# A change to a kernel

A Trainium2 kernel in raw Bass. Each change is traced through the code before it is run; then its result is given, and at the end why.

## The inputs

From the reference program:

~~~python
kernel_name = 'mk_pixart_seq_d2_seqx_r4_36a305'
~~~

The reference program's inputs, by name, type and shape:

~~~text
x: float32 [8, 256, 256]
cond_1024: float32 [8, 256]
ctx_768: float32 [8, 120, 192]
L0_xcond_ln1_w: float32 [256]
L0_xcond_ln1_b: float32 [256]
L0_xcond_g1_w: float32 [256, 256]
L0_xcond_g1_b: float32 [256]
L0_xcond_b1_w: float32 [256, 256]
L0_xcond_b1_b: float32 [256]
L0_xcond_ln2_w: float32 [256]
L0_xcond_ln2_b: float32 [256]
L0_xcond_g2_w: float32 [256, 256]
L0_xcond_g2_b: float32 [256]
L0_xcond_b2_w: float32 [256, 256]
L0_xcond_b2_b: float32 [256]
L0_xcond_sa_wq: float32 [256, 1024]
L0_xcond_sa_wkv: float32 [256, 2048]
L0_xcond_sa_wo: float32 [1024, 256]
L0_xcond_sa_bo: float32 [256]
L0_xcond_ca_lnc_w: float32 [192]
L0_xcond_ca_lnc_b: float32 [192]
L0_xcond_ca_wq: float32 [256, 1024]
L0_xcond_ca_wkv: float32 [192, 2048]
L0_xcond_ca_wo: float32 [1024, 256]
L0_xcond_ca_bo: float32 [256]
L0_xcond_ff_w1: float32 [256, 1024]
L0_xcond_ff_b1: float32 [1024]
L0_xcond_ff_w2: float32 [1024, 256]
L0_xcond_ff_b2: float32 [256]
L1_xcond_W_ada: float32 [256, 1536]
L1_xcond_b_ada: float32 [1536]
L1_xcond_W_qkv: float32 [256, 768]
L1_xcond_b_qkv: float32 [768]
L1_xcond_W_proj: float32 [256, 256]
L1_xcond_b_proj: float32 [256]
L1_xcond_W_ctx: float32 [192, 256]
L1_xcond_b_ctx: float32 [256]
L1_xcond_W_q: float32 [256, 256]
L1_xcond_W_k: float32 [256, 256]
L1_xcond_W_v: float32 [256, 256]
L1_xcond_W_out: float32 [256, 256]
L1_xcond_b_out: float32 [256]
L1_xcond_W_fc1: float32 [256, 1024]
L1_xcond_b_fc1: float32 [1024]
L1_xcond_W_fc2: float32 [1024, 256]
L1_xcond_b_fc2: float32 [256]
~~~

## The kernel

This version passes the check below. Parts that the changes do not touch are left out, as marked.

~~~python
from contextlib import ExitStack
import numpy as np
import concourse.bass as bass
from concourse import mybir
F32 = mybir.dt.float32
F16 = mybir.dt.float16
ALU = mybir.AluOpType
ACT = mybir.ActivationFunctionType
AX_X = mybir.AxisListType.X
P = 128
NB, N, D = 8, 256, 256
KD = D // P
TT = N // P
H = 16
NC, DC = 120, 192
TURNS = NB // 2
HI, LO = 0, 1
PARTS = ((HI, HI), (HI, LO), (LO, HI))
W_SCALE = 64.0
P_SCALE = 1024.0
AHEAD = 4
CHUNK = 1024
COLS = {}
def _columns():
    at = 0
    for name, c in (("ln1_w", 2), ("ln1_b", 2), ("ln2_w", 2), ("ln2_b", 2), ("g1_b", 2), ("b1_b", 2),
                    ("g2_b", 2), ("b2_b", 2), ("lnc_w", 2), ("lnc_b", 2), ("ff_b1", 8), ("b_ada", 12),
                    ("b_qk", 4), ("b_ctx", 2), ("b_fc1", 8)):
        COLS[name] = at
        at += c
    return at
NCOLS = _columns()
class Stage:
    def __init__(self, nc, ctx, index, name, kind, coef, eps, DH=0, cross=False, rope=False, gelu=None, order=0):
        self.index, self.name, self.kind, self.coef, self.eps = index, name, kind, coef, eps
        self.cross, self.rope, self.gelu, self.order = cross, rope, gelu, order
        self.att = kind == "att"
        def sem(what):
            return ctx.enter_context(nc.semaphore(f"{name}_{what}"))
        if self.att:
            self.DH = DH
            self.NK = NC if cross else N
            self.KP = NC if cross else P
            self.KT = self.NK // self.KP
            self.TH = P // DH
            self.M = H * DH // P
            self.HU = 4 if cross else 2
            self.HG = 256 // DH
            self.NG = H // self.HG
            self.UI = self.HG // self.HU
            self.U = self.NG * TT * self.UI
            self.NO = self.NG * TT
            self.NQK = self.M
            self.NV = (2 * self.KT) if DH == 64 else 1
            self.s_ready = sem("s_ready")
            self.max_ready = sem("max_ready")
            self.p_ready = sem("p_ready")
            self.pt_ready = sem("pt_ready")
            self.pt_hi = sem("pt_hi")
            self.pt_copied = sem("pt_copied")
            self.av_done = sem("av_done")
            self.rinv_ready = sem("rinv_ready")
            self.o_ready = sem("o_ready")
            self.oT_hi = sem("oT_hi")
            self.oT_done = sem("oT_done")
            self.v_hi = sem("v_hi")
            self.v_ready = sem("v_ready")
            self.vbias = DH == 16 and not cross
            if self.vbias:
                self.v_raw = sem("v_raw")
            self.qk_raw = sem("qk_raw")
            self.qk_out = sem("qk_out")
            if rope:
                self.rope_step = sem("rope_step")
            if cross:
                self.ctx_in = [sem(f"ctx_in{k}") for k in (0, 1)]
                self.chat_ready = sem("chat_ready")
                self.c_f32 = sem("c_f32")
                self.c_hi = sem("c_hi")
                self.cT_ready = sem("cT_ready")
                if rope:
                    self.ctx_stats = sem("ctx_stats")
                    self.ctx_sums = sem("ctx_sums")
                    self.ctx_veps = sem("ctx_veps")
                    self.ctx_rstd = sem("ctx_rstd")
                else:
                    self.c_raw = sem("c_raw")
        else:
            self.g_f32 = sem("g_f32")
            self.g_hi = sem("g_hi")
            self.g_ready = sem("g_ready")
    def norms(self):
        return [("next", w, 0) for w in ["LN"] + ["CN"] * self.cross + ["LX"] + ["CX"] * self.cross]
    def inputs(self):
        return [("next", w, j) for w, j in [("LNT", 0)] + [("CT", 0)] * self.cross
                + [("CP", 0)] * (self.cross and not self.rope)
                + ([("QK", j) for j in range(self.NQK)] if self.att else [])]
    def values(self):
        return [("next", "V", j) for j in range(self.NV)] if self.att else []
    def head(self, n):
        out = []
        if self.att:
            if 0 <= n - 2:
                out.append(("next", "T", n - 2))
            out += [("next", "S", n), ("next", "E", n)]
        return out
    def first_steps(self):
        out = [("next", "W", (self, c)) for c in range(self.chunks)] + self.norms() + self.inputs() + self.values()
        for n in range(AHEAD):
            out += self.head(n)
        return out
    def steps(self, nxt, heavy=None):
        split = [("own", "W", (heavy, c)) for c in range(heavy.chunks)] if heavy else []
        side = nxt.inputs() if nxt else []
        norms = nxt.norms() if nxt else []
        values = nxt.values() if nxt else []
        out = []
        if not self.att:
            half = len(norms) // 2
            out = norms[:half] + [("own", "F1", j) for j in range(2)] + norms[half:]
            out += [("own", "F1", j) for j in range(2, 4)] + side + values
            for n in range(AHEAD if nxt else 0):
                out += nxt.head(n)
            return out + [("own", "WO", 0)] + split
        due = []
        first_side = AHEAD + 2
        slots = max(1, self.U - first_side)
        for n in range(AHEAD, self.U + AHEAD):
            if n < self.U:
                out.append(("own", "S", n))
            if n - 2 < self.U:
                out.append(("own", "T", n - 2))
            if n < self.U:
                out.append(("own", "E", n))
            elif nxt:
                out += nxt.head(n - self.U)
            if n == AHEAD:
                out += norms[:len(norms) // 2]
            if n == AHEAD + 1:
                out += norms[len(norms) // 2:]
            if split and n > AHEAD:
                out.append(split.pop(0))
            if first_side <= n < self.U:
                k = n - first_side
                out += side[k * len(side) // slots:(k + 1) * len(side) // slots]
            if n >= self.U:
                k = n - self.U
                out += values[k * len(values) // AHEAD:(k + 1) * len(values) // AHEAD]
            while due and due[0][0] <= n:
                out.append(("own", "OT", due.pop(0)[1]))
            out.append(("own", "AV", n - 4))
            if (n - 4) % self.UI == self.UI - 1:
                due.append((n + 2, (n - 4) // self.UI))
        out += [("own", "OT", n) for _, n in due]
        return out + [("own", "WO", 0)] + split
JOBS = ("LNT", "CT", "CP", "QK", "V", "OT", "F1", "WO")
def count_jobs(steps):
    return sum(s[1] in JOBS for s in steps)
def build(nc, x_dram, ctx_dram, condT, cols, ropes, rows, weights, out):
    with ExitStack() as ctx:
        def sb(name, shape, dtype=F32):
            return ctx.enter_context(nc.sbuf_tensor(name, shape, dtype))
        def sem(name):
            return ctx.enter_context(nc.semaphore(name))
        stages = [
            Stage(nc, ctx, 0, "sa0", "att", 0, 1e-5, DH=64, rope=True, order=0),
            Stage(nc, ctx, 1, "ca0", "att", 0, 1e-5, DH=64, cross=True, rope=True, order=1),
            Stage(nc, ctx, 2, "ff0", "ffn", 1, 1e-5, gelu=ACT.Gelu),
            Stage(nc, ctx, 3, "sa1", "att", 2, 1e-6, DH=16, order=2),
            Stage(nc, ctx, 4, "ca1", "att", 3, 1e-6, DH=16, cross=True, order=3),
            Stage(nc, ctx, 5, "ff1", "ffn", 4, 1e-6, gelu=ACT.Gelu_apprx_tanh),
        ]
        xs = [x_dram] + [nc.dram_tensor(f"x_after_{st.name}", [NB, N, D], F32, kind="Internal").ap()
                       for st in stages[:-1]] + [out]
        coef_dram = nc.dram_tensor("coefs", [5, NB, P, 4], F32, kind="Internal").ap()
        WSIZE = 8192
        wsplit = [sb(f"wsplit{k}", [P, 2, WSIZE], F16) for k in (0, 1)]
        wload = [sb(f"wload{k}", [P, CHUNK]) for k in (0, 1)]
        chunks = []
        for st in stages:
            pieces = {}
            for src, k, n, at in weights[st.index].values():
                for kt in range(k):
                    col_, rows_ = at + kt * n, min(P, src.shape[0] - kt * P)
                    pieces.setdefault(col_ // CHUNK, []).append(
                        (col_ % CHUNK, rows_, n, src[kt * P:kt * P + rows_, :]))
            chunks.append([pieces[c] for c in sorted(pieces)])
            st.chunks = len(pieces)
        colsb = sb("colsb", [P, NCOLS])
        condsb = sb("condsb", [P, KD, NB])
        silub = sb("silub", [P, KD, NB])
        esb = sb("esb", [P, KD, NB])
        modsb = sb("modsb", [P, 20, NB])
        coefsb = sb("coefsb", [P, 5, NB, 4])
        ropesb = sb("ropesb", [P, 4, N])
        rowsb = sb("rowsb", [P, 7, D])
        ident = sb("ident", [P, P])
        headmask = sb("headmask", [P, 8])
        halfpow = sb("halfpow", [P, 2])
        epsb = sb("epsb", [P, 2, TT])
        tick = sb("tick", [P, 1])
        zero = sb("zero", [P, 1])
        bq4 = sb("bq4", [P, 2])
        xt = [sb(f"xt{k}", [P, TT, D]) for k in (0, 1)]
        xb = [sb(f"xb{k}", [P, TT, D]) for k in (0, 1)]
        yt = [sb(f"yt{k}", [P, TT, D]) for k in (0, 1)]
        coef = [sb(f"coef{k}", [P, 4]) for k in (0, 1)]
        ctxt = [sb(f"ctxt{k}", [P, DC]) for k in (0, 1)]
        chat = sb("chat", [P, DC])
        c32 = sb("c32", [P, 2, NC])
        cT = sb("cT", [P, 2, 2, NC], F16)
        cRaw = sb("cRaw", [P, 2, 2, NC], F16)
        stats = sb("stats", [P, TT, 6])
        mv = sb("mv", [P, TT, 2])
        veps = sb("veps", [P, TT])
        rstd = sb("rstd", [P, TT])
        cstats = sb("cstats", [P, 6])
        cmv = sb("cmv", [P, 2])
        cveps = sb("cveps", [P, 1])
        crstd = sb("crstd", [P, 1])
        xhat = sb("xhat", [P, TT, D])
        h32 = sb("h32", [P, KD, N])
        hT = sb("hT", [P, 2, KD, N], F16)
        qT = [sb(f"qT{k}", [P, 8, N]) for k in (0, 1)]
        kbd = [sb(f"kbd{k}", [P, H, N]) for k in (0, 1)]
        ksb = sb("ksb", [P, 2, N])
        v32 = sb("v32", [P, TT, D])
        vaug = [sb(f"vaug{k}", [P, 2, 2 * H * 65], F16) for k in (0, 1)]
        sh = [sb(f"sh{k}", [P, 2 * N]) for k in (0, 1)]
        t1 = [sb(f"t1_{k}", [P, 2 * N]) for k in (0, 1)]
        negmax = [sb(f"negmax{k}", [P, 4]) for k in (0, 1)]
# ... lines 232 to 236 left out
        def bank(name):
            return ctx.enter_context(nc.psum_tensor(name, [P, 512], F32))
# ... lines 239 to 270 left out
        def wview(st, name):
            k, n, at = weights[st.index][name][1:4]
            return wsplit[st.index % 2][:, :, at:at + k * n].rearrange("p s (k n) -> p s k n", k=k)
        def vview(t):
            st = t.st
            return vaug[t.par][:, :, 0:st.KT * H * (st.DH + 1)].rearrange("p s (t h d) -> p s t h d", t=st.KT, h=H)
        def kview(t):
            flat = kbd[t.par][:, :, :].rearrange("p h n -> p (h n)")
            return flat[:, 0:H * t.st.NK].rearrange("p (h n) -> p h n", h=H)
        class Batch:
            def __init__(self, st, i, par):
                self.st, self.i, self.par = st, i, par
                self.B = 2 * i + par
                self.G = 2 * i + (par + NB * st.index)
                self.GP = i + TURNS * st.index
        class Jobs:
            def __init__(self, i, per_turn, at):
                self.i, self.per_turn, self.at = i, per_turn, at
            def slot(self):
                j, self.at = self.at, self.at + 1
                return j % 2, self.i * (self.per_turn // 2) + j // 2, self.i * self.per_turn + j + 1
        def chunks_before(st, c):
            return sum(len(x) for x in chunks[:st.index]) + c
        def loads_before(st, c):
            g = chunks_before(st, c)
            flat = [x for stage_chunks in chunks for x in stage_chunks]
            return sum(len(x) for x in flat[g % 2:g:2])
        def walk(eng, run, enter, begin=None):
            enter(stages[0])
# ... lines 300 to 302 left out
            for s, st in enumerate(stages):
# ... lines 304 to 310 left out
                i = TURNS - 1
                nxt = stages[s + 1] if s + 1 < len(stages) else None
                run(Batch(st, i, 0), Batch(st, i, 1), Jobs(0, 0, at), st.steps(st, nxt))
                at += per
# ... lines 315 to 320 left out
        def _(sp):
# ... lines 322 to 328 left out
            def load_x(t, b):
                st = t.st
                if not (st.index == 0 and b is t.par):
                    sp.wait_ge(xhat_ready, t.G - 1)
                    sp.wait_ge(xb_ready, t.G - 1)
# ... lines 334 to 343 left out
            def store_y(t, b):
                sp.wait_ge(y_ready, t.G + 1)
                sp.dma_start(xs[t.st.index + 1][b].rearrange("(t p) d -> p t d", p=P), yt[t.par][:, :, :])\
                    .then_inc(stored[t.par], 16)
# ... lines 348 to 354 left out
            for s, st in enumerate(stages):
                nxt = stages[s + 1] if s + 1 < len(stages) else None
                with sp.Fori(0, TURNS - 1) as i:
                    for par in (0, 1):
# ... lines 359 to 364 left out
            for par in (0, 1):
                sp.wait_ge(stored[par], 16 * TURNS * len(stages) + 1)
        @block.gpsimd
        def _(pool):
# ... lines 369 to 386 left out
            def blank(st, par):
                t = Batch(st, 0, par)
                g.memset(kbd[par][:, :, :], 0.0)
                for kt in range(st.KT):
                    g.memset(vview(t)[:, HI, kt, :, st.DH], 1.0)
                    last = g.memset(vview(t)[:, LO, kt, :, st.DH], 0.0)
                last.then_inc(kv_blank, 1)
                pool.wait_ge(kv_blank, 2 * st.order + par + 1)
            def enter(st):
                if st.att:
                    if st.index:
                        pool.wait_ge(y_ready, NB * st.index - 1)
                    else:
                        pool.wait_ge(mod_mm, 1)
                    blank(st, 0)
                    if st.index == 0:
                        blank(st, 1)
            def norm_rstd(t):
                pool.wait_ge(ln_sums, t.G + 1)
                g.tensor_tensor(veps[:, :], mv[:, :, 1], epsb[:, t.st.index // 3, :], ALU.add)\
                    .then_inc(ln_veps, 1)
                pool.wait_ge(ln_veps, t.G + 1)
                g.tensor_tensor(rstd[:, :], veps[:, :], halfpow[:, :], ALU.pow).then_inc(ln_rstd, 1)
                pool.wait_ge(x_in[t.par], 32 * (t.GP + 1))
                g.tensor_tensor(xb[t.par][:, :, :], xt[t.par][:, :, :],
                                rowsb[:, t.st.index, :].unsqueeze(1).to_broadcast([P, TT, D]), ALU.add)\
                    .then_inc(xb_ready, 1)
            def ctx_norm_rstd(t):
                st = t.st
                pool.wait_ge(st.ctx_sums, t.B + 1)
                g.tensor_tensor(cveps[0:NC, :], cmv[0:NC, 1:2], epsb[0:NC, 0, 0:1], ALU.add)\
                    .then_inc(st.ctx_veps, 1)
                pool.wait_ge(st.ctx_veps, t.B + 1)
                g.tensor_tensor(crstd[0:NC, :], cveps[0:NC, :], halfpow[0:NC, 0:1], ALU.pow)\
                    .then_inc(st.ctx_rstd, 1)
            def finish_qk(t, j):
# ... lines 423 to 444 left out
                elif j == 1:
# ... lines 446 to 451 left out
                    last.then_inc(st.qk_out, 1)
            def run(own, nxt, jobs, steps):
                for whose, what, j in steps:
                    if what == "LN":
                        norm_rstd(nxt)
                    elif what == "CN" and nxt.st.rope:
                        ctx_norm_rstd(nxt)
                    elif what == "QK":
                        finish_qk(nxt, j)
                    elif what == "F1":
                        pool.wait_ge(own.st.g_f32, own.B * 4 + j + 1)
                        g.tensor_tensor(oT[:, HI, 2 * j:2 * j + 2, :].rearrange("p m n -> p (m n)"),
                                        t1[j % 2][:, :], zero[:, :].to_broadcast([P, 2 * N]), ALU.add)\
                            .then_inc(own.st.g_hi, 1)
            def begin(st):
                if st.att and st.index:
                    pool.wait_ge(y_ready, NB * st.index)
                    blank(st, 1)
            walk(pool, run, enter, begin)
        @block.scalar
        def _(act):
            a = nc.scalar
            def load_chunk(st, c):
                for col_, rows_, n, src in chunks[st.index][c]:
                    act.dma_start(wload[chunks_before(st, c) % 2][0:rows_, col_:col_ + n], src)\
                        .then_inc(w_in[chunks_before(st, c) % 2], 16)
            def begin(st):
                if st.index + 1 < len(stages):
                    nxt = stages[st.index + 1]
                    act.wait_ge(w_ready, chunks_before(nxt, 0))
                    for c in range(2):
                        load_chunk(nxt, c)
# ... lines 484 to 491 left out
            def col(name, c, rows_=P):
                return colsb[0:rows_, COLS[name] + c:COLS[name] + c + 1]
            def run(own, nxt, jobs, steps):
                    for whose, what, j in steps:
                        t = own if whose == "own" else nxt
                        st, B = t.st, t.B
                        if what in JOBS:
# ... lines 499 to 501 left out
                        if what == "W":
                            ws, c = j
                            at = chunks_before(ws, c)
                            if 1 <= c < ws.chunks - 1:
                                act.wait_ge(w_ready, at)
                                load_chunk(ws, c + 1)
                            act.wait_ge(w_in[at % 2], 16 * (loads_before(ws, c) + len(chunks[ws.index][c])))
                            a.activation(wsplit[ws.index % 2][:, HI, c * CHUNK:(c + 1) * CHUNK],
                                         wload[at % 2][:, :], ACT.Copy, scale=W_SCALE).then_inc(w_hi, 1)
                        elif what == "LNT":
                            act.wait_ge(pj_ready, count)
                            act.wait_ge(x_in[t.par], 32 * (t.GP + 1))
                            c = coef[t.par]
                            a.activation(h32[:, 0, :], pv[:, 0, :], ACT.Identity, scale=c[:, 0:1], bias=c[:, 2:3])
                            a.activation(h32[:, 1, :], pv[:, 1, :], ACT.Identity, scale=c[:, 1:2], bias=c[:, 3:4])\
                                .then_inc(h_f32, 1)
                            act.wait_ge(h_f32, t.G + 1)
                            act.sem_inc(pj_free[k], 1)
                            a.activation(hT[:, HI], h32[:, :, :], ACT.Copy).then_inc(h_hi, 1)
                        elif what in ("CT", "CP"):
                            act.wait_ge(pj_ready, count)
                            per = 1 if st.rope else 2
                            nth = B * per + (what == "CP") + 1
                            rows_ = P if what == "CP" else DC - P
                            for m, r in ((0, P), (1, rows_)):
                                src = ps[0:r, m * NC:(m + 1) * NC]
                                if what == "CP":
                                    last = a.activation(c32[0:r, m, :], src, ACT.Identity, scale=1 / W_SCALE,
                                                        bias=col("b_ctx", m))
                                elif st.rope:
                                    last = a.activation(c32[0:r, m, :], src, ACT.Identity,
                                                        scale=col("lnc_w", m, r), bias=col("lnc_b", m, r))
                                else:
                                    last = a.activation(c32[0:r, m, :], src, ACT.Copy)
                            last.then_inc(st.c_f32, 1)
                            act.wait_ge(st.c_f32, nth)
                            act.sem_inc(pj_free[k], 1)
                            dst = cT if what == "CP" or st.rope else cRaw
                            a.activation(dst[:, HI, 0, :], c32[:, 0, :], ACT.Copy)
                            a.activation(dst[0:rows_, HI, 1, :], c32[0:rows_, 1, :], ACT.Copy).then_inc(st.c_hi, 1)
                        elif what == "QK" and not st.rope:
                            act.wait_ge(pj_ready, count)
                            for m in (0, 1):
                                if j == 0:
                                    last = a.activation(qT[t.par][:, m, :], pv[:, m, :], ACT.Identity, scale=0.25 / W_SCALE,
                                                        bias=0.0 if st.cross else bq4[:, m:m + 1])
                                else:
                                    if m == 0 and not (isinstance(B, int) and B == 0):
                                        act.wait_ge(st.qk_out, B)
                                    last = a.activation(ksb[:, m, 0:st.NK], ps[:, m * st.NK:(m + 1) * st.NK],
                                                        ACT.Identity, scale=1 / W_SCALE,
                                                        bias=0.0 if st.cross else col("b_qk", 2 + m))
                            last.then_inc(st.qk_raw, 1)
                            act.wait_ge(st.qk_raw, B * 2 + j + 1)
                            act.sem_inc(pj_free[k], 1)
                        elif what == "V":
                            if st.vbias:
                                act.wait_ge(st.v_raw, B + 1)
                                for tt in range(TT):
                                    last = a.activation(vview(t)[:, HI, tt, :, 0:16],
                                                        v32[:, tt, :].rearrange("p (h d) -> p h d", h=H), ACT.Copy)
                            else:
                                act.wait_ge(pj_ready, count)
                                tt, h0, nh = (j // 2, 8 * (j % 2), 8) if st.DH == 64 else (0, 0, H)
                                last = a.activation(vview(t)[0:st.KP, HI, tt, h0:h0 + nh, 0:st.DH],
                                                    ps[0:st.KP, 0:nh * st.DH].rearrange("p (h d) -> p h d", h=nh),
                                                    ACT.Copy, scale=1 / W_SCALE)
                            last.then_inc(st.v_hi, 1)
                        elif what == "E":
                            act.wait_ge(st.max_ready, B * st.U + j + 1)
                            if j >= 2:
                                act.wait_ge(st.pt_ready, B * st.U + j - 1)
                            for hh in range(st.HU):
                                c = slice(hh * st.NK, (hh + 1) * st.NK)
                                last = a.activation(prob[j % 2][:, c], ps_s[j % 2][:, c], ACT.Exp,
                                                    bias=negmax[j % 2][:, hh:hh + 1])
                            last.then_inc(st.p_ready, 1)
                        elif what == "T":
                            act.wait_ge(st.pt_ready, B * st.U + j + 1)
                            if j >= 4:
                                act.wait_ge(st.av_done, B * st.U + j - 3)
                            elif whose == "next" and own and own.st.att:
                                act.wait_ge(own.st.av_done, (own.B + 1) * own.st.U + j - 3)
                            a.activation(probT[j % 4][0:st.KP, HI, :], ps_t[j % 2][0:st.KP, :], ACT.Copy,
                                         scale=P_SCALE).then_inc(st.pt_hi, 1)
                        elif what == "OT":
                            act.wait_ge(pj_ready, count)
                            g_, tt = j // TT, j % TT
                            a.activation(oT[:, HI, 2 * g_:2 * g_ + 2, tt * P:tt * P + P],
                                         ps[:, 0:256].rearrange("p (f n) -> p f n", f=2), ACT.Copy)\
                                .then_inc(st.oT_hi, 1)
                        elif what == "F1":
                            act.wait_ge(pj_ready, count)
                            if j >= 2:
                                act.wait_ge(st.g_ready, B * 4 + j - 1)
                            name = "ff_b1" if st.index == 2 else "b_fc1"
                            for m in (0, 1):
                                last = a.activation(t1[j % 2][:, m * N:(m + 1) * N], pv[:, m, :], st.gelu,
                                                    scale=1 / W_SCALE, bias=col(name, 2 * j + m))
                            last.then_inc(st.g_f32, 1)
                            act.wait_ge(st.g_f32, B * 4 + j + 1)
                            act.sem_inc(pj_free[k], 1)
            walk(act, run, lambda st: None, begin)
        @block.vector
        def _(dve):
            v = nc.vector
            dve.wait_ge(silu_step, 2)
            v.tensor_scalar(esb[:, :, :], esb[:, :, :], 1.0, None, ALU.add).then_inc(mod_step, 1)
            dve.wait_ge(mod_step, 1)
            v.reciprocal(esb[:, :, :], esb[:, :, :]).then_inc(mod_step, 1)
            dve.wait_ge(mod_step, 2)
            v.tensor_tensor(silub[:, :, :], esb[:, :, :], condsb[:, :, :], ALU.mult).then_inc(mod_step, 1)
            dve.wait_ge(mod_mm, 1)
            bias_at = [COLS["g1_b"] + c for c in range(8)] + [COLS["b_ada"] + c for c in range(12)]
            gains = (0, 1, 4, 5, 10, 11, 14, 15, 18, 19)
            for c, at in enumerate(bias_at):
                last = v.tensor_scalar(modsb[:, c, :], ps_j[0][:, c * NB:(c + 1) * NB], colsb[:, at:at + 1],
                                       1.0 if c in gains else 0.0, ALU.add, ALU.add)
            last.then_inc(mod_step, 1)
            dve.wait_ge(mod_step, 4)
            for s in range(5):
                for k in range(KD):
                    if s < 2:
                        w = colsb[:, COLS[("ln1_w", "ln2_w")[s]] + k:COLS[("ln1_w", "ln2_w")[s]] + k + 1]
                        b_ = colsb[:, COLS[("ln1_b", "ln2_b")[s]] + k:COLS[("ln1_b", "ln2_b")[s]] + k + 1]
                        gain, shift = modsb[:, 4 * s + k, :], modsb[:, 4 * s + 2 + k, :]
                        v.tensor_scalar(coefsb[:, s, :, k], gain, w, None, ALU.mult)
                        last = v.scalar_tensor_tensor(coefsb[:, s, :, 2 + k], gain, b_, shift, ALU.mult, ALU.add)
                    else:
                        c = 8 + 4 * (s - 2)
                        v.tensor_copy(coefsb[:, s, :, k], modsb[:, c + 2 + k, :])
                        last = v.tensor_copy(coefsb[:, s, :, 2 + k], modsb[:, c + k, :])
            last.then_inc(coef_ready, 1)
            dve.wait_ge(param_in, 64)
            dve.wait_ge(ident_step, 6)
            def norm(t):
                xs_ = xt[t.par]
                dve.wait_ge(x_in[t.par], 32 * (t.GP + 1))
                for tt in range(TT):
                    last = v.bn_stats(stats[:, tt, :], xs_[:, tt, :])
                last.then_inc(ln_stats, 1)
                dve.wait_ge(ln_stats, t.G + 1)
                v.memset(tick[:, :], 0.0)
                for tt in range(TT):
                    last = v.bn_aggr(mv[:, tt, :], stats[:, tt, :])
                last.then_inc(ln_sums, 1)
            def normalise(t):
                xs_ = xt[t.par]
                dve.wait_ge(ln_rstd, t.G + 1)
                if not (isinstance(t.G, int) and t.G == 0):
                    dve.wait_ge(h_ready, t.G)
                for tt in range(TT):
                    last = v.tensor_scalar(xhat[:, tt, :], xs_[:, tt, :], mv[:, tt, 0:1],
                                           rstd[:, tt:tt + 1], ALU.subtract, ALU.mult)
                last.then_inc(xhat_ready, 1)
            def norm_ctx(t):
                st = t.st
                rows_ = ctxt[t.par][0:NC, :]
                dve.wait_ge(st.ctx_in[t.par], 16 * (t.i + 1))
                if st.rope:
                    v.bn_stats(cstats[0:NC, :], rows_).then_inc(st.ctx_stats, 1)
                    dve.wait_ge(st.ctx_stats, t.B + 1)
                    v.memset(tick[:, :], 0.0)
                    v.bn_aggr(cmv[0:NC, :], cstats[0:NC, :]).then_inc(st.ctx_sums, 1)
            def normalise_ctx(t):
                st = t.st
                rows_ = ctxt[t.par][0:NC, :]
                if st.rope:
                    dve.wait_ge(st.ctx_rstd, t.B + 1)
                    v.tensor_scalar(chat[0:NC, :], rows_, cmv[0:NC, 0:1], crstd[0:NC, 0:1],
                                    ALU.subtract, ALU.mult).then_inc(st.chat_ready, 1)
                else:
                    v.tensor_copy(chat[0:NC, :], rows_).then_inc(st.chat_ready, 1)
            def run(own, nxt, jobs, steps):
                    for whose, what, j in steps:
                        t = own if whose == "own" else nxt
                        st, B = t.st, t.B
                        if what in JOBS:
# ... lines 680 to 719 left out
                        elif what == "CX":
                            normalise_ctx(t)
                        elif what == "QK" and st.rope:
                            half = st.NQK // 2
                            isk = j >= half
# ... lines 725 to 764 left out
                        elif what == "T":
                            dve.wait_ge(st.pt_hi, B * st.U + j + 1)
                            dst = probT[j % 4][0:st.KP]
                            v.scalar_tensor_tensor(dst[:, LO], ps_t[j % 2][0:st.KP, :], P_SCALE, dst[:, HI],
                                                   ALU.mult, ALU.subtract).then_inc(st.pt_copied, 1)
                        elif what == "AV" and j % st.UI == st.UI - 1:
                            n = j // st.UI
                            dve.wait_ge(st.av_done, B * st.U + j + 1)
                            w = st.DH + 1
                            o = ps_o[n % 2][:, 0:st.HG * w].rearrange("p (h d) -> p h d", h=st.HG)
# ... lines 775 to 794 left out
        def _(pe):
            te = nc.tensor
            pe.wait_ge(param_in, 64)
            pe.wait_ge(mod_w_in, 16 * len(weights["mod"]))
            pe.wait_ge(mod_step, 3)
            tile = 0
# ... lines 801 to 813 left out
            def enter(st):
                if st.index:
                    pe.wait_ge(w_ready, chunks_before(st, st.chunks))
            def project(ps_out, lhsT, rhs, rows_):
                todo = [(k, r, a_, b_) for k, r in enumerate(rows_) for a_, b_ in PARTS]
                for n, (k, r, a_, b_) in enumerate(todo):
                    last = te.matmul(ps_out, lhsT(a_, k, r), rhs(b_, k, r), start=(n == 0),
                                     stop=(n == len(todo) - 1))
                return last
            def run(own, nxt, jobs, steps):
                    for whose, what, j in steps:
                        t = own if whose == "own" else nxt
                        st, B = t.st, t.B
                        if what in JOBS:
                            k_, before, _count = jobs.slot()
                            ps = ps_j[k_]
                            pv = ps[:, :].rearrange("p (m n) -> p m n", m=2)
                            pe.wait_ge(pj_free[k_], before + 1)
                        if what == "LNT" and st.index == 0 and own is None:
                            pe.wait_ge(w_ready, chunks_before(st, st.chunks))
                        if what == "LNT":
                            pe.wait_ge(xhat_ready, t.G + 1)
                            for f in range(KD):
                                for tt in range(TT):
                                    last = te.transpose(pv[:, f, tt * P:(tt + 1) * P],
                                                        xhat[:, tt, f * P:(f + 1) * P], ident[:, :])
                        elif what == "CT":
                            pe.wait_ge(st.chat_ready, B + 1)
                            te.transpose(ps[:, 0:NC], chat[0:NC, 0:P], ident[0:NC, 0:NC])
                            last = te.transpose(ps[0:64, NC:2 * NC], chat[0:NC, P:DC], ident[0:NC, 0:NC])
                        elif what == "CP":
                            pe.wait_ge(st.c_raw, B + 1)
                            w = wview(st, "wctx")
                            for m in (0, 1):
                                last = project(ps[:, m * NC:(m + 1) * NC],
                                               lambda s, k, r: w[0:r, s, k, m * P:(m + 1) * P],
                                               lambda s, k, r: cRaw[0:r, s, k, :], (P, DC - P))
                        elif what == "QK":
                            half = st.NQK // 2
                            isk = j >= half
                            if j == 0:
                                pe.wait_ge(h_ready, t.G + 1)
                            if j == half and st.cross:
                                pe.wait_ge(st.cT_ready, B + 1)
                            w = wview(st, "wk" if isk else "wq")
                            n = st.NK if isk else N
                            src = cT if isk and st.cross else hT
                            rows_ = (P, DC - P) if isk and st.cross and st.rope else (P, P)
                            for mm in (0, 1):
                                m = 2 * (j % half) + mm
                                last = project(ps[:, mm * n:(mm + 1) * n],
                                               lambda s, k, r: w[0:r, s, k, m * P:(m + 1) * P],
                                               lambda s, k, r: src[0:r, s, k, 0:n], rows_)
                        elif what == "V":
                            w = wview(st, "wv")
                            src = cT if st.cross else hT
                            rows_ = (P, DC - P) if st.cross and st.rope else (P, P)
                            if st.DH == 64:
                                tt, hf = j // 2, j % 2
                                last = project(ps[0:st.KP, :],
                                               lambda s, k, r: src[0:r, s, k, tt * P:tt * P + st.KP],
                                               lambda s, k, r: w[0:r, s, k, hf * 512:(hf + 1) * 512], rows_)
                            else:
                                for tt in range(st.KT):
                                    last = project(ps[0:st.KP, tt * 256:(tt + 1) * 256],
                                                   lambda s, k, r: src[0:r, s, k, tt * P:tt * P + st.KP],
                                                   lambda s, k, r: w[0:r, s, k, :], rows_)
                        elif what == "S":
                            if j == 0:
                                if st.rope:
                                    pe.wait_ge(st.qk_out, (B + 1) * st.NQK)
                                else:
                                    pe.wait_ge(st.qk_raw, (B + 1) * 2)
                                    pe.wait_ge(st.qk_out, B + 1)
                            if j >= 2:
                                pe.wait_ge(st.p_ready, B * st.U + j - 1)
                            grp, rest = j // (TT * st.UI), j % (TT * st.UI)
                            tt, h0 = rest // st.UI, grp * st.HG + (rest % st.UI) * st.HU
                            kv = kview(t)
                            step = min(st.HU, st.TH)
                            for h in range(h0, h0 + st.HU, step):
                                c = (h - h0) * st.NK
                                last = te.matmul(ps_s[j % 2][:, c:c + step * st.NK],
                                                 qT[t.par][:, h // st.TH, tt * P:(tt + 1) * P],
                                                 kv[:, h:h + step, :], start=True, stop=True)
                            last.then_inc(st.s_ready, 1)
                        elif what == "T":
                            pe.wait_ge(st.p_ready, B * st.U + j + 1)
                            if j >= 2:
                                pe.wait_ge(st.pt_copied, B * st.U + j - 1)
                            elif own and own.st.att:
                                pe.wait_ge(own.st.pt_copied, (own.B + 1) * own.st.U + j - 1)
                            for blk in range(4):
                                last = te.transpose(ps_t[j % 2][0:st.KP, blk * P:(blk + 1) * P],
                                                    prob[j % 2][:, blk * st.KP:(blk + 1) * st.KP], ident[:, :])
                            last.then_inc(st.pt_ready, 1)
                        elif what == "AV":
                            if j == 0:
                                pe.wait_ge(st.v_ready, (B + 1) * st.NV)
                                pe.wait_ge(kv_blank, 2 * st.order + t.par + 1)
                            pe.wait_ge(st.pt_copied, B * st.U + j + 1)
                            n = j // st.UI
                            if j % st.UI == 0:
                                if n >= 2:
                                    pe.wait_ge(st.o_ready, B * st.NO + n - 1)
                            grp, rest = j // (TT * st.UI), j % (TT * st.UI)
                            w = st.DH + 1
                            for hh in range(st.HU):
                                pos = (rest % st.UI) * st.HU + hh
                                for kt in range(st.KT):
                                    blk = hh * st.KT + kt
                                    for n_part, (pp, vp) in enumerate(PARTS):
                                        last = te.matmul(ps_o[n % 2][:, pos * w:(pos + 1) * w],
                                                         probT[j % 4][0:st.KP, pp, blk * P:(blk + 1) * P],
                                                         vview(t)[0:st.KP, vp, kt, grp * st.HG + pos, :],
                                                         start=(kt == 0 and n_part == 0),
                                                         stop=(kt == st.KT - 1 and n_part == 2))
                            last.then_inc(st.av_done, 1)
                        elif what == "OT":
                            pe.wait_ge(st.o_ready, B * st.NO + j + 1)
                            for f in (0, 1):
                                last = te.transpose(ps[:, f * P:(f + 1) * P], osb[j % 2][:, f * P:(f + 1) * P],
                                                    ident[:, :])
                        elif what == "F1":
                            if j == 0:
                                pe.wait_ge(h_ready, t.G + 1)
                            w = wview(st, "w1")
                            for mm in (0, 1):
                                m = 2 * j + mm
                                last = project(pv[:, mm, :], lambda s, k, r: w[:, s, k, m * P:(m + 1) * P],
                                               lambda s, k, r: hT[:, s, k, :], (P, P))
                        elif what == "WO":
                            w = wview(st, "wo")
                            if st.att:
                                pe.wait_ge(st.oT_done, (B + 1) * st.NO)
                                kt_n = st.M
                            else:
                                pe.wait_ge(st.g_ready, (B + 1) * 4)
                                kt_n = 8
                            for tt in range(TT):
                                last = project(pv[:, tt, :], lambda s, k, r: oT[:, s, k, tt * P:(tt + 1) * P],
                                               lambda s, k, r: w[:, s, k, :], (P,) * kt_n)
                        if what in JOBS:
                            last.then_inc(pj_ready, 1)
            walk(pe, run, enter)
def kernel(**inputs):
    import concourse.bacc as _bacc
    from concourse import mybir as _mybir
    from concourse.bass_utils import run_bass_kernel_spmd as _run
    nc = _bacc.Bacc("TRN2", target_bir_lowering=False, num_devices=1)
    arrays = {}
    def dram(name, a):
        a = np.ascontiguousarray(a)
        arrays[name] = a
        return nc.dram_tensor(name, a.shape, _mybir.dt.from_np(a.dtype), kind="ExternalInput").ap()
    L0, L1 = "L0_xcond_", "L1_xcond_"
    g = {k: np.asarray(v) for k, v in inputs.items()}
    def columns(v):
        v = np.concatenate([v, np.zeros((-len(v)) % P, v.dtype)])
        return v.reshape(-1, P).T
    qkv_b = g[L1 + "b_qkv"]
    order = [g[L0 + "ln1_w"], g[L0 + "ln1_b"], g[L0 + "ln2_w"], g[L0 + "ln2_b"], g[L0 + "g1_b"], g[L0 + "b1_b"],
             g[L0 + "g2_b"], g[L0 + "b2_b"], g[L0 + "ca_lnc_w"], g[L0 + "ca_lnc_b"], g[L0 + "ff_b1"],
             g[L1 + "b_ada"], qkv_b[0:2 * D], g[L1 + "b_ctx"], g[L1 + "b_fc1"]]
    cols = dram("in_cols", np.concatenate([columns(v) for v in order], axis=1))
    condT = dram("in_condT", g["cond_1024"].reshape(NB, KD, P).transpose(2, 1, 0))
    rows = dram("in_rows", np.stack([g[L0 + "sa_bo"], g[L0 + "ca_bo"], g[L0 + "ff_b2"], g[L1 + "b_proj"],
                                     g[L1 + "b_out"], g[L1 + "b_fc2"], qkv_b[2 * D:3 * D]]))
    f32 = np.float32
    inv = (f32(1.0) / np.power(f32(10000.0), np.arange(0, 64, 2, dtype=f32) / f32(64))).astype(f32)
    ang = (np.arange(N, dtype=f32)[:, None] * inv[None, :]).astype(f32)
# ... lines 985 to 989 left out
    def w(name):
        return dram("in_" + name, g[name])
    def place(*items):
        out, at = {}, 0
        for name, src, n in items:
            k = -(-src.shape[0] // P)
            out[name] = (src, k, n, at)
            at += k * n
        return out
# ... lines 999 to 1012 left out
    for name in ("g1_w", "b1_w", "g2_w", "b2_w", "W_ada"):
        src = w((L1 if name == "W_ada" else L0) + name)
        mod.append((name, KD, src.shape[1], at if name != "W_ada" else 0, src))
        at += KD * src.shape[1]
    weights["mod"] = mod
    x = dram("in_x", g["x"])
    context = dram("in_ctx", g["ctx_768"])
    out = nc.dram_tensor("out_0", [NB, N, D], _mybir.dt.float32, kind="ExternalOutput").ap()
# ... lines 1021 to 1024 left out
~~~

## The check

Each version is built for the chip and then run in the instruction-level simulator with its race detector on. The run must end, and the outputs must be finite and agree with the reference within bounds. A version can fail by a data race, a semaphore race, a deadlock, NaN or inf, wrong values, a read of memory that it has not written, or a refusal by the build. The simulator fills memory that was never written with NaN and refuses most reads of bytes that still belong to an earlier tile.

## Change 1, to the kernel above

~~~diff
--- before.py
+++ after.py
@@ -18,7 +18,7 @@
 PARTS = ((HI, HI), (HI, LO), (LO, HI))
 W_SCALE = 64.0
 P_SCALE = 1024.0
-AHEAD = 4
+AHEAD = 2
 CHUNK = 1024
 COLS = {}
 def _columns():
@@ -100,8 +100,6 @@
     def head(self, n):
         out = []
         if self.att:
-            if 0 <= n - 2:
-                out.append(("next", "T", n - 2))
             out += [("next", "S", n), ("next", "E", n)]
         return out
     def first_steps(self):
@@ -125,14 +123,14 @@
         due = []
         first_side = AHEAD + 2
         slots = max(1, self.U - first_side)
-        for n in range(AHEAD, self.U + AHEAD):
+        for n in range(AHEAD, self.U + 4):
             if n < self.U:
                 out.append(("own", "S", n))
             if n - 2 < self.U:
                 out.append(("own", "T", n - 2))
             if n < self.U:
                 out.append(("own", "E", n))
-            elif nxt:
+            elif nxt and n - self.U < AHEAD:
                 out += nxt.head(n - self.U)
             if n == AHEAD:
                 out += norms[:len(norms) // 2]
@@ -145,11 +143,12 @@
                 out += side[k * len(side) // slots:(k + 1) * len(side) // slots]
             if n >= self.U:
                 k = n - self.U
-                out += values[k * len(values) // AHEAD:(k + 1) * len(values) // AHEAD]
+                out += values[k * len(values) // 4:(k + 1) * len(values) // 4]
             while due and due[0][0] <= n:
                 out.append(("own", "OT", due.pop(0)[1]))
-            out.append(("own", "AV", n - 4))
-            if (n - 4) % self.UI == self.UI - 1:
+            if n >= 4:
+                out.append(("own", "AV", n - 4))
+            if n >= 4 and (n - 4) % self.UI == self.UI - 1:
                 due.append((n + 2, (n - 4) // self.UI))
         out += [("own", "OT", n) for _, n in due]
         return out + [("own", "WO", 0)] + split
~~~

### Trace

1. The diff, hunk by hunk.
 - Constant: `AHEAD` goes from 4 to 2. It sets the units issued ahead for the next batch, the start of the `steps` loop, the norm positions and `first_side`.
 - `head(n)`: the `("next", "T", n - 2)` entry is dropped, leaving S and E. This touches `ps_t`, `probT`, `pt_ready`, `pt_hi` and `pt_copied`.
 - Loop bound: `range(AHEAD, self.U + 4)`, and heads only while `n - self.U < AHEAD`.
 - Values: spread over the literal 4 instead of `AHEAD`.
 - AV and `due`: guarded by `n >= 4`.

2. Unit counts. For sa0, DH=64 and not cross: HU=2, HG=4, NG=4, UI=2, TT=2, so U=16. For ca0, HU=4, UI=1, U=8. For sa1, DH=16: HG=16, NG=1, HU=2, UI=8, U=16. For ca1: HU=4, UI=4, U=8.

3. Step lists for sa0. Before the change, the head gave S0 E0 S1 E1 T0 S2 E2 T1 S3 E3, all marked "next"; the own loop started at n=4 with S4, T2, E4, AV0. Now the head gives S0 E0 S1 E1. The own loop starts at n=2 with `("own","S",2)`, `("own","T",0)`, `("own","E",2)`. Then n=3 gives S3, T1, E3, and n=4 gives S4, T2, E4, AV0. A middle trip, n=9, gives S9, T7, E9, AV5. At n=16: T14, the next S0 E0, values, AV12. At n=17: T15, the next S1 E1, AV13. At n=18 and n=19: AV14 and AV15. Each S, T, E and AV index occurs once per batch, so the coverage is complete. The novelty is that T0 and T1 are now marked "own".

4. Job slots. `slot()` is called for LNT, CT, CP, QK, V, OT, F1 and WO. Do the counts move? The side slices run k from 0 to slots-1, where slots = U-4 = 12 (4 when U=8), and the last slice ends at `len(side)`. The values slices run k=0..3 over 4 and also end at `len(values)`. The due list gives NO entries as before. The number of jobs per batch is therefore unchanged, and every engine that calls `walk` goes through the same list.

5. Norms and weight chunks. `n == AHEAD` and `n == AHEAD + 1` are now 2 and 3, both inside the range, so each norm is issued once. The side work starts at n=4 at the earliest, after LX at n=3. `split` pops one entry per trip from n=3, and anything left over is appended at the end. No entry is lost.

6. The prelude on S and E. PE S2 runs `if j >= 2: pe.wait_ge(st.p_ready, B * st.U + j - 1)`, which is p_ready >= 1 for batch 0. ACT raises it on the last Exp of E0, which comes after `max_ready` >= 1. That wait orders the reuse of `ps_s[0]` against the Exp. DVE's max lines are left out; as `max_ready` feeds the Exp, no new hazard shows on the printed lines. S3 would need p_ready >= 2, given by E1.

7. Now T on PE. Which branch does T0 take? The code is:
 `pe.wait_ge(st.p_ready, B * st.U + j + 1)`
 `if j >= 2: pe.wait_ge(st.pt_copied, B * st.U + j - 1)`
 `elif own and own.st.att: pe.wait_ge(own.st.pt_copied, (own.B + 1) * own.st.U + j - 1)`.
 In the old order T0 and T1 were always "next", so `own` named the preceding batch and (own.B+1)·U+j-1 was the count at its T14 or T15. In the new order T0 and T1 are "own", so `t = own` and `own` is the very batch being transposed.

8. Numbers for sa0 batch 0. p_ready >= 1 is met by E0. Then j=0 is not >= 2. `own` is a `Batch`, which defines neither `__bool__` nor `__len__`, so it is true, and `own.st.att` is true. PE waits for pt_copied >= (0+1)·16+0-1 = 15. The semaphore `sa0_pt_copied` starts with no increments.

9. Who raises pt_copied? Only DVE's T step: `dve.wait_ge(st.pt_hi, B * st.U + j + 1)`, then the `scalar_tensor_tensor` with `.then_inc(st.pt_copied, 1)`. It needs pt_hi >= 1. ACT raises pt_hi after `act.wait_ge(st.pt_ready, B * st.U + j + 1)`, that is pt_ready >= 1. PE raises pt_ready on the last of the four transposes in T0, which sits behind the wait for 15. The cycle is PE T0 -> pt_copied -> pt_hi -> pt_ready -> PE T0. Could PE pass T0 by other means? Its stream is in program order, and T1..T14, which would bring the count to 15, all follow.

10. Is batch 0 really run with `own` set? Some `walk` lines are left out, but the printed call is `run(Batch(st, i, 0), Batch(st, i, 1), Jobs(0, 0, at), st.steps(st, nxt))`, so own steps run with `own` a batch. Even at i=3 in that printed call, B=6 and T0 waits for 7·16-1 = 111, while completed batches 0..5 give at most 96. The same gap of 15 holds for any B. For U=8 stages the gap is 7. Every attention batch is affected; the first occurs in sa0.

11. Other places. ACT T for j<4 has `elif whose == "next" and own and own.st.att` guarding `probT[j % 4]` against the preceding batch's AV. With T0 and T1 now "own", that wait on `av_done` is gone. Does it expose `probT[0]` to AV12 of the preceding batch? PE issues AV12..AV15 before the new T0, and ACT waits on the new T0's pt_ready. The Trainium skill's page on TensorE says matmuls complete in program order, so that increment also covers the earlier AVs. That closes the read side. ACT E2 `if j >= 2` waits for pt_ready >= 1, which keeps `prob[0]` until T0 has read it; in this version ACT has already stopped one step earlier, at T0.

12. Weighing. The work before the stop (mod setup, first norms, QK, V, S0, S1, S2, E0, E1) gains no new unordered access on the printed lines, so no race is expected to be reported first. The stop in steps 8 and 9 does not depend on timing: PE stands at pt_copied >= 15 with the count at 0, ACT at pt_ready >= 1, DVE at the latest at pt_hi >= 1. The forecast is a deadlock in the first attention batch.

Verdict before the run: it deadlocks (chance of passing: 2 in 100).

### Result

The version deadlocked.

~~~text
DeadlockException: Deadlock detected!
simulate(): machine quiescent with 17 timeline(s) still parked — deadlock:
  Core 0: PE waits for DVE, DVE waits for ACT, ACT waits for PE.
  The program has branches, so an instruction said to be still to come may never run.
  Core 0: PE is stuck at I-8276 (Matmult, kernel.py:906): sa0_pt_copied (Sem105) is 0 and must be >= 15. DVE I-4655 (TensorScalarPtr, kernel.py:767) would add 1, but DVE is stuck at it; 63 more instructions would add to it.
  Core 0: DVE is
~~~

## Trying a fix

Steps 7 to 9 of the trace found this. The stuck Matmult at kernel.py:906 is the T0 transpose behind (0+1)*16+0-1 = 15, `sa0_pt_copied` is 0, and DVE I-4655 would supply only the first increment. The message is cut at the second entry, DVE's.

~~~diff
--- before.py
+++ after.py
@@ -901,5 +901,5 @@
                             if j >= 2:
                                 pe.wait_ge(st.pt_copied, B * st.U + j - 1)
-                            elif own and own.st.att:
+                            elif whose == "next" and own and own.st.att:
                                 pe.wait_ge(own.st.pt_copied, (own.B + 1) * own.st.U + j - 1)
                             for blk in range(4):
~~~

T0 and T1, now marked "own", skip the wait that nothing could meet. Both `ps_t` banks are still free: PE issues the preceding batch's last AV first, and that waits for `pt_copied` to cover its last T. `probT` and `prob` stay ordered by `pt_ready`, which PE raises after the earlier AVs. The remaining risk lies in left-out lines, which the earlier norms and side jobs may meet in a new order; it looks small. Chance of passing: 88 in 100.

The patched version passed the check.

The pass confirms that T0 and T1 need no cross-batch wait on PE. The patch cures the fault and adds no order. It gives up nothing of the change. As `head` no longer issues T, the guarded branch cannot be reached, nor can the matching `whose == "next"` branch in ACT's T step; both could be deleted. The patched version was not run on a chip.

## Why change 1 failed

A target built from `own` holds only while `own` is the batch whose increments the wait is to count. "next" steps kept to that, as `own` was then the preceding batch, or None before the first.

In the passing kernel, where PE made this wait, the preceding batch's T steps, which PE had already issued, supply the total. A chip would hang too (not run): the Trainium skill's page on debugging hangs names unsatisfiable semaphore waits as a cause.

The trace in hindsight. Steps 7 to 9 decided it, with the right wait, value and cycle. Two slips in step 7. The first: "In the old order T0 and T1 were always "next", so `own` named the preceding batch". They were always "next", but before the very first batch there is no preceding one; the guards `own and` and `own is None` provide for None. The second: "T14 or T15" fits only a preceding batch of 16 units; with 8 units it is T6 or T7. The conclusion is unaffected.

Recounted: 16 and 8 units, 111 against 96, and gaps of 15 and 7 all hold. The result settles step 10's doubt about left-out `walk` lines: `own` was set in the first batch. Step 6 left DVE's max lines unseen; the pass of the patched version reports no race there. Step 11's closing of `probT` reuse agrees with the patched version, in which ACT's `av_done` wait for the preceding batch is never reached.

To carry over. When a schedule change moves a step between the "next" and the "own" list, re-evaluate each wait that uses `own` or `whose` with the new batch, and compare its target with the increments that can be made without the waiting step.
